# A change to a kernel

A Trainium2 kernel in raw Bass. Each change is traced through the code before it is run; then its result is given, and at the end why.

## The inputs

From the reference program:

~~~python
kernel_name = 'mk_adj_preln_d1_adj_256_b18c82'
_drawn_inputs = setup_inputs
def setup_inputs(seed: int = 0):
    np.random.seed(seed)
    _w = jnp.asarray
    def _rec_inputs():
        import jax
        import jax.numpy as jnp
        _gk = jax.random.key(seed)
        x = -0.000929 + 1 * jax.random.normal(jax.random.fold_in(_gk, 1), (8192, 256), jnp.float32)
        _w = (1.0 + jnp.arange(8192, dtype=jnp.float32)) ** -0.5
        _w = _w / _w.mean()
        _pij = jnp.clip(0.00195312 * _w[:, None] * _w[None, :], 0.0, 1.0)
        _a = jax.random.uniform(jax.random.fold_in(_gk, 2), (8192, 8192)) < _pij
        _a = jnp.logical_or(_a, jnp.eye(8192, dtype=bool))
        _af = _a.astype(jnp.float32)
        _af = _af * jax.random.uniform(jax.random.fold_in(_gk, 3), (8192, 8192), jnp.float32, 0.05, 1)
        adj = _af
        return x, adj
    x, adj = _rec_inputs()
    def _L0_gnn_setup():
        import jax, jax.numpy as jnp
        import numpy as np
        N = 4096
        IN = 256
        H = 8
        D = 32
        ALPHA = 0.2
        key = jax.random.key(seed)
        ks = jax.random.split(key, 9)
        xav = lambda k, sh: jax.random.normal(k, sh, jnp.float32) * np.float32(np.sqrt(2.0 / (sh[0] + sh[-1])))
        return {'x': jax.random.normal(ks[0], (N, IN), jnp.float32), 'adj_matrix': jax.random.uniform(ks[1], (N, N), jnp.float32), 'W': xav(ks[2], (H * D, IN)), 'We': xav(ks[3], (H, 1)), 'be': jnp.zeros((H,), jnp.float32), 'a_src': xav(ks[4], (H, D)), 'a_dst': xav(ks[5], (H, D)), 'Wr': xav(ks[6], (H * D, IN)), 'br': jnp.zeros((H * D,), jnp.float32)}
    _L0_gnn_all = _L0_gnn_setup()
    _L0_gnn_in = {k: v for k, v in _L0_gnn_all.items() if k in ('W', 'We', 'be', 'a_src', 'a_dst', 'Wr', 'br', )}
    del _L0_gnn_all
    return {
        "x": x,
        "adj": adj,
        "L0_gnn_W": _L0_gnn_in["W"],
        "L0_gnn_We": _L0_gnn_in["We"],
        "L0_gnn_be": _L0_gnn_in["be"],
        "L0_gnn_a_src": _L0_gnn_in["a_src"],
        "L0_gnn_a_dst": _L0_gnn_in["a_dst"],
        "L0_gnn_Wr": _L0_gnn_in["Wr"],
        "L0_gnn_br": _L0_gnn_in["br"],
    }
def setup_inputs(seed=0):
    import zlib
    import numpy as np
    out = dict(_drawn_inputs(seed))
    spreads = {'L0_gnn_be': (0.0, 2.0), 'L0_gnn_br': (0.0, 0.1)}
    factors = {'L0_gnn_We': 2.95, 'L0_gnn_a_src': 2.996}
    for name, (base, spread) in spreads.items():
        noise = np.random.default_rng([zlib.crc32(name.encode()), seed]).standard_normal(out[name].shape)
        drawn = base * np.exp(spread * noise) if base else spread * noise
        out[name] = jnp.asarray(drawn.astype(out[name].dtype))
    for name, factor in factors.items():
        out[name] = (out[name] * factor).astype(out[name].dtype)
    return out
~~~

## The kernel

This version passes the check below. Parts that the changes do not touch are left out, as marked.

~~~python
from contextlib import ExitStack
import numpy as np
import concourse.bass as bass
from concourse import mybir
ALU = mybir.AluOpType
ACT = mybir.ActivationFunctionType
F32 = mybir.dt.float32
U32 = mybir.dt.uint32
I32 = mybir.dt.int32
AX_X = mybir.AxisListType.X
P = 128
N = 8192
IN = 256
H = 8
D = 32
HD = H * D
TILES = N // P
UNITS = TILES // 2
ROW = HD + H
ALPHA = 0.2
EPS = 1e-5
NEG = -1e30
PAD = 8
JBITS = 17
LOW = (1 << JBITS) - 1
GSLOTS = 86
LANES = 4
PIECES = 8
PIECE = N // PIECES
FIRST = 1
HEAD = 9
WINDOWS = (((0, 8, 16),), ((8, 24, 8),), ((24, 48, 4), (48, 64, 2)), ((64, 128, 2),))
WINDOW_AT = ((0, 6144), (1, 6144), (0, 0), (1, 0))
WINDOW_K = (60, 37, 29, 22)
WINDOW_SEGS = (
    (0, 8, 16, 24, 32, 41, 50, 60, 70, 80, 91, 105, 119, 134, 149, 167, 186, 205, 226, 249, 272, 299, 326, 355, 386, 418,
     453, 491, 530, 571, 615, 661, 711, 765, 823, 888, 965, 992),
    (0, 8, 17, 29, 43, 60, 79, 100, 123, 158, 195, 234, 275, 317, 362, 424, 486, 551, 619, 704, 791, 881, 989, 1100, 1230,
     1359, 1513, 1676, 1853, 1920),
    (0, 8, 20, 33, 51, 75, 101, 131, 164, 201, 241, 284, 331, 382, 436, 493, 572, 657, 747, 841, 938, 1039, 1141, 1246,
     1353, 1467, 1605, 1745, 1894, 2046, 2213, 2380, 2555, 2772, 2990, 3212, 3441, 3701, 3965, 4235, 4509, 4795, 5085,
     5379, 5681, 5987, 6144),
    (0, 10, 28, 53, 78, 111, 155, 206, 263, 327, 399, 475, 560, 652, 750, 852, 962, 1080, 1201, 1333, 1472, 1615, 1764,
     1920, 2149, 2390, 2632, 2886, 3147, 3410, 3683, 3958, 4246, 4534, 4829, 5132, 5445, 5765, 6085, 6144))
WINDOW_EXACT = (4, 1, 1, 0)
NV = len(WINDOWS)
PARTS = max(n for rows in WINDOWS for _, _, n in rows)
ML = 2 * H
GROUPS = ((1, (75, 48, 39)),
          (4, (50, 32, 28, 24)),
          (8, (36, 26, 24, 22, 20, 18, 17, 15)),
          (16, (29, 20, 18, 16, 15, 14, 13, 11)),
          (24, (25, 17, 15, 14, 13, 12, 11, 9)),
          (32, (22, 15, 14, 13, 12, 11, 10, 8)),
          (40, (23, 15, 13, 12, 10, 9, 8, 7)),
          (48, (23, 13, 12, 11, 10, 9, 8, 7)),
          (56, (20, 13, 11, 10, 9, 8, 7, 6)))
SEGS = {1: (35, 2.3), 2: (26, 2.0), 3: (19, 2.0), 4: (17, 1.9), 8: (14, 2.1), 14: (12, 1.8), 16: (9, 2.0), 24: (9, 2.1), 32: (7, 2.0),
        48: (7, 1.6)}
FOUND = (7, 9, 10, 11, 14, 16, 18, 20, 21, 22)
LEAD = 13
LISTS = (WINDOW_K,) + tuple(ks for _, ks in GROUPS)
GMAX = max(len(ks) for ks in LISTS)
KLIST = max(ks[0] for ks in LISTS)
KMAX = 8 * (KLIST // 8 + 1)
VMAX = 8 * max([n for n, _ in SEGS.values()] + [len(b) - 1 for b in WINDOW_SEGS])
WIDE = max(len(ks) * (HEAD + 2 * ks[0]) for ks in LISTS)
VALID = max(len(ks) * ks[0] for ks in LISTS)
RANKS = max(len(ks) * (ks[0] + 1) for ks in LISTS)
OUTS = 4
LATE = 3
GROUP = 8
HALF = N // 2
class Source:
    def __init__(self, c, t, group, place):
        self.c, self.t, self.K, self.group, self.place = c, t, group.K, group, place
        self.rounds = self.K // 8 + 1
        if t is None:
            self.bounds, self.exact = WINDOW_SEGS[place], WINDOW_EXACT[place]
            self.buf, self.col = WINDOW_AT[place]
        else:
            self.shape = SEGS[max(a for a in SEGS if a <= t)]
            self.bounds, self.exact = segments(*self.shape), 0
            self.buf, self.col = c % 2, 0
        self.segs = len(self.bounds) - 1
    def windows(self):
        p = 0
        for r0, r1, n in WINDOWS[self.place]:
            for w in range(n):
                yield p, r0, r1, N * w * w // (n * n), N * (w + 1) * (w + 1) // (n * n)
                p += r1 - r0
class Unit:
    def __init__(self, u, K, group, place):
        self.u, self.K, self.group, self.place = u, K, group, place
        self.partial = group.t0 is None
        self.act_slots = 2 * K // 5
        self.parts = 2 if K < 30 else 3 if K < 40 else 8
    def dve_parts(self):
        n = self.K - self.act_slots
        cuts = [n * i // self.parts for i in range(self.parts + 1)]
        return list(zip(cuts[:-1], cuts[1:]))
    def slots(self, lo, hi):
        at, n = (self.ring + lo) % GSLOTS, hi - lo
        first = min(n, GSLOTS - at)
        return [(lo, at, first)] + ([(lo + first, 0, n - first)] if n > first else [])
    def slot(self, k):
        return self.slots(k, k + 1)[0][1]
class Group:
    def __init__(self, g, t0, ks, first):
        self.g, self.t0, self.ks, self.n, self.K = g, t0, ks, len(ks), ks[0]
        self.W, self.D = HEAD + 2 * ks[0], ks[0] + 1
        self.first, self.listed = first, first + self.n
def plan():
    sources, units, groups = [], [], []
    for g, (t0, ks) in enumerate(((None, WINDOW_K),) + GROUPS):
        group = Group(g, t0, ks, len(units))
        groups.append(group)
        for i, K in enumerate(ks):
            sources.append(Source(len(sources), None if t0 is None else t0 + i, group, i))
            units.append(Unit(len(units), K, group, i))
    found = [FOUND[u] if u < len(FOUND) else min(len(sources), u + LEAD) for u in range(len(units))]
    for group in groups[1:]:
        group.ranked_at = min(u for u in range(len(units)) if found[u] >= group.listed)
        group.placed_at = group.ranked_at + 1
        group.dealt_after = min(max(group.placed_at + 1, group.first - 3), group.first - 1)
        group.loaded_after = min(group.dealt_after + 1, group.first - 1)
        assert group.placed_at < group.dealt_after <= group.loaded_after < group.first
    groups[0].deal_seq, groups[0].load_seq = 0, NV
    at, owner, part_sums, acts, issued = 0, [None] * GSLOTS, 0, 0, NV + 1
    for un in units:
        un.ring = at
        un.free_at = [owner[un.slot(k)] for k in range(un.K)]
        un.parts_before, un.act_before = part_sums, acts
        for n, (lo, hi) in enumerate(un.dve_parts()):
            for k in range(lo, hi):
                owner[un.slot(k)] = ("part_sum", part_sums + n + 1)
        for k in range(un.K - un.act_slots, un.K):
            owner[un.slot(k)] = ("tile_sum", un.u + 1)
        part_sums += un.parts
        acts += un.act_slots
        at = (at + un.K) % GSLOTS
        un.gather_seq = issued
        issued += un.K
        if un.u >= LATE:
            done = units[un.u - LATE]
            done.store_seq = issued
            issued += 2 if done.partial else 1
        for group in groups[1:]:
            if group.dealt_after == un.u:
                group.deal_seq = issued
                issued += group.n
            if group.loaded_after == un.u:
                group.load_seq = issued
                issued += 1
    for un in units[-LATE:]:
        un.store_seq = issued
        issued += 1
    return sources, units, groups, found, issued
def segments(n, power):
    bounds = [0]
    for s in range(1, n + 1):
        bounds.append(max(bounds[-1] + 8, int(round(N * (s / n) ** power))))
    return bounds
def gat_kernel(nc, x, adj, W, We, be, a_src, a_dst, Wr, br, out):
    table = nc.dram_tensor("table", (N + PAD, ROW), F32, kind="Internal").ap()
    resid = nc.dram_tensor("resid", (N, HD), F32, kind="Internal").ap()
    dst_rows = nc.dram_tensor("dst_rows", (H, N), F32, kind="Internal").ap()
    own_scores = nc.dram_tensor("own_scores", (P, H), F32, kind="Internal").ap()
    part_out = nc.dram_tensor("part_out", (NV * P, HD), F32, kind="Internal").ap()
    part_ml = nc.dram_tensor("part_ml", (NV * P, ML), F32, kind="Internal").ap()
    with ExitStack() as ctx:
        sources, units, groups, found, issued = plan()
        lists = [nc.dram_tensor(f"lists{group.g}", (group.n * P, group.W), F32, kind="Internal").ap() for group in groups]
        def sb(name, shape, dt=F32):
            return ctx.enter_context(nc.sbuf_tensor(name, shape, dt))
        def sem(name):
            return ctx.enter_context(nc.semaphore(name))
        banks = ctx.enter_context(nc.psum_tensor("banks", [P, 8, 512], F32))
# ... lines 179 to 203 left out
        stage, dealt = (arena[:, GSLOTS * ROW + i * 2 * WIDE:GSLOTS * ROW + (i + 1) * 2 * WIDE].rearrange(
            "p (b w) -> p b w", b=2) for i in range(2))
        work = sb("work", [P, max(5 * VMAX + 4 * KMAX, 2 * TILES * D)])
        val8, idx8, jpad, key_lo, key_hi = (work[:, i * VMAX:(i + 1) * VMAX] for i in range(5))
        idx8, jpad, key_lo, key_hi = (w.bitcast(U32) for w in (idx8, jpad, key_lo, key_hi))
# ... lines 209 to 215 left out
        def spare(width):
            left[0] += width
            assert left[0] <= 2 * TILES * D
            return work[:, left[0] - width:left[0]]
        numbers = spare(KLIST + 1)
        limits = spare(len(LISTS) * (KLIST + 1)).rearrange("p (g d) -> p g d", d=KLIST + 1)
        valid = spare(VALID)
        degree = sb("degree", [P, GMAX])
# ... lines 224 to 242 left out
        def part(width):
            at[0] += width
            return gflat[:, at[0] - width:at[0]]
# ... lines 246 to 253 left out
        br_all = part(HD)
        window_base = [part(8 * so.segs) for so in sources[:NV]]
        window_u = part(NV).bitcast(U32)
        window_no, window_sq, row_no, steps3 = (part(n) for n in (NV, NV, 1, 8))
        stat = part(4 * 12).rearrange("p (u b n) -> p u b n", u=4, b=2)
        mv = part(4 * 4).rearrange("p (u b n) -> p u b n", u=4, b=2)
        nmean = part(4 * 2).rearrange("p (u b) -> p u b", u=4)
        rstd = part(4 * 2).rearrange("p (u b) -> p u b", u=4)
        sdev = part(4 * 2).rearrange("p (u b) -> p u b", u=4)
        assert at[0] <= GSLOTS * ROW
        bias_m = gflat[:, 0:N]
        dst_bc = gflat[:, N:2 * N]
        u_sb = [adj_sb[:, 1, :], gflat[:, 2 * N:3 * N]]
        a_t = adj_sb[:, 0, :]
        pt_sb = [pre[:, 0, 0:512], pre[:, 1, 0:512], w_all[:, 0, 0:512], w_all[:, 1, 0:512]]
        h_sb = [work[:, 0:TILES * D], work[:, TILES * D:2 * TILES * D]]
        ot_sb = sb("ot_sb", [D, 2, P])
        umax = sb("umax", [P, 2])
        ushift = sb("ushift", [P, 2])
        uleak = sb("uleak", [P, 2])
        nmax = sb("nmax", [P, 2])
        uden2 = sb("uden2", [P, 2, 2])
        uden = sb("uden", [P, 2])
        urec = sb("urec", [P, 2])
        dres = prob[:, 0, 0:HD]
        dout = prob[:, 0, HD:2 * HD]
        comb = adj_sb[:, 1, 0:PARTS * HD].rearrange("p (w n) -> p w n", w=PARTS)
        comb_ml = adj_sb[:, 1, PARTS * HD:PARTS * (HD + ML)].rearrange("p (w n) -> p w n", w=PARTS)
        comb_at = [PARTS * (HD + ML)]
        def comb_part(width):
            comb_at[0] += width
            return adj_sb[:, 1, comb_at[0] - width:comb_at[0]]
        comb_w = comb_part(PARTS * H).rearrange("p (w h) -> p w h", w=PARTS)
        comb_max, comb_sum, comb_rec = (comb_part(H) for _ in range(3))
        comb_out = comb_part(HD)
        S = {n: sem(n) for n in (
            "ones_set", "held", "ident_set", "blk_zero", "blk_in", "w_in", "small_in", "wt_done", "wt_copied",
            "x_in0", "x_in1", "x_in2", "x_in3", "x_free", "bn_done", "mv_done", "sd_done", "eps_set", "nmean_done", "rstd_done", "hn_done", "hnT_ps", "hnT_done",
            "proj_done", "hd_copied", "s_done", "res_done", "br_added",
            "hd_out0", "hd_out1", "res_out0", "res_out1", "pad_set",
            "window_zero", "window_in0", "window_in1", "window_in2", "window_in3", "window_step", "own_out", "own_in",
            "window_or", "ids_set", "comb_clear", "comb_in", "comb_maxed", "comb_shift", "comb_exp", "comb_mul", "comb_summed", "comb_inv",
            "comb_weight", "comb_scaled", "comb_done", "comb_out", "pad_out", "base_set",
            "lower_set", "consts_set",
            "adj_in00", "adj_in01", "adj_in10", "adj_in11", "maxed", "scanned", "jshift", "masked_keys", "keyed", "sorted_",
            "dec", "decoded", "pre_done", "flag_a", "flag_b",
            "headed", "validated", "counted", "compared", "above_summed", "rank_ps", "rank_picked", "rank_added", "ranked",
            "over_a", "over_b", "over_c",
            "landed0", "landed1", "landed2", "landed3", "z1", "z2", "z3", "z_ready", "exped", "summed_p", "recip",
            "weighted", "part_sum", "tile_sum", "evac",
            "fl_t", "fl_max", "fl_row", "fl_ready", "gr_ready", "act_weighted", "d_rows",
            "d_adj", "d_free", "d_mask", "d_ot", "d_oT", "d_dst0", "d_dst1", "d_w", "d_h0", "d_h1", "d_acc", "d_u1", "d_m1", "d_m2", "d_m", "d_leak", "d_own", "d_src", "d_exp",
            "d_tr", "d_ev", "d_used", "d_pv", "d_sum", "d_rec", "d_fin", "d_res", "d_out")}
        def hold(eng, semaphore, value):
            eng.wait_ge(semaphore, value)
            eng.sem_inc(S["held"], 1)
        def flagged_tiles(eng, body):
            with eng.Fori(0, TILES // GROUP) as gr:
                some = eng.value_load(group_row[0:1, bass.ds(gr, 1)], min_val=0, max_val=1)
                with eng.If(some > 0):
                    with eng.Fori(0, GROUP) as r:
                        t = gr * GROUP + r
                        flag = eng.value_load(flag_row[0:1, bass.ds(t, 1)], min_val=0, max_val=1)
                        with eng.If(flag > 0):
                            body(eng, t)
        def landed(eng, seq):
            for lane in range(LANES):
                if seq > lane:
                    eng.wait_ge(S[f"landed{lane}"], 16 * ((seq - lane + LANES - 1) // LANES))
        def record(un):
            return dealt[:, un.group.g % 2, un.place * un.group.W:(un.place + 1) * un.group.W]
        def staged(so):
            return stage[:, so.group.g % 2, so.place * so.group.W:(so.place + 1) * so.group.W]
        def pairs(rec, K):
            return rec[:, HEAD:HEAD + 2 * K].rearrange("p (k two) -> p k two", two=2)
        def listed(eng, un):
            landed(eng, un.group.load_seq + 1)
        def own_head(group):
            if group.t0 is None:
                return ids[:, 0:NV], window_scores[:, :, :], window_flags[:, :]
            rows = slice(group.t0, group.t0 + group.n)
            return ids[:, rows], s_all[:, rows, :], flags[:, rows]
        segs_before = [sum(so.segs for so in sources[:c]) for c in range(len(sources))]
        def scans_of(so, n):
            return sum(lo < (n + 1) * PIECE for lo in so.bounds[:-1])
        def loads_before(so):
            return sum(o.t is not None and o.buf == so.buf for o in sources[:so.c])
        last_find = min(u for u in range(len(units)) if found[u] == len(sources))
        comb_clear_at, comb_shift_at, comb_out_at, comb_store_at = (last_find + i for i in (0, 2, 3, 5))
        load_adj = lambda t: adj[bass.ts(t, P), :]
        by_unit = lambda a, u: a[bass.ts(u, 2 * P), :].rearrange("(b p) n -> p b n", p=P)
        block = ctx.enter_context(nc.Block())
        @block.sync
        def _(sp):
# ... lines 348 to 359 left out
            def load_x(u):
                if u >= 4:
                    sp.wait_ge(S["x_free"], u - 3)
                sp.dma_start(x_sb[:, u % 4, :, :], by_unit(x, u)).then_inc(S[f"x_in{u % 4}"], 16)
# ... lines 364 to 366 left out
            for k in range(NV):
                so = sources[k]
                for p, r0, r1, c0, c1 in so.windows():
                    sp.dma_start(adj_sb[p:p + r1 - r0, so.buf, so.col:so.col + c1 - c0], adj[r0:r1, c0:c1]
# ... lines 371 to 376 left out
            for k in range(NV):
                for p, r0, r1, c0, c1 in sources[k].windows():
                    sp.dma_start(window_scores[p:p + r1 - r0, k, :], own_scores[r0:r1, :]).then_inc(S["own_in"], 16)
            for u in range(8, UNITS):
                load_x(u)
            for so in sources[NV:]:
                c, b = so.c, so.buf
                for n in range(PIECES):
                    cols = slice(n * PIECE, (n + 1) * PIECE)
                    lane = S[f"adj_in{b}{n % 2}"]
                    sp.wait_ge(S["scanned"], segs_before[c - 2] + scans_of(sources[c - 2], n))
                    if n >= 2:
                        sp.wait_ge(lane, 16 * (loads_before(so) * (PIECES // 2) + n // 2))
                    sp.dma_start(adj_sb[:, b, cols], load_adj(so.t)[:, cols]).then_inc(lane, 16)
            landed(sp, units[NV - 1].store_seq + 2)
            sp.wait_ge(S["comb_clear"], 2)
            base = 0
# ... lines 394 to 429 left out
        def _(pool):
# ... lines 431 to 438 left out
            for (n, power), base in seg_base.items():
                bounds = segments(n, power)
                for s in range(n):
                    last = pool.memset(base[:, 8 * s:8 * s + 8], float((bounds[s] + PAD) << JBITS))
            for so in sources[:NV]:
                for n in range(so.segs):
                    last = pool.memset(window_base[so.c][:, 8 * n:8 * n + 8], float((so.bounds[n] + PAD) << JBITS))
# ... lines 446 to 477 left out
            def turn(seq):
                if seq >= LANES:
                    pool.wait_ge(S[f"landed{seq % LANES}"], 16 * (seq // LANES))
                return S[f"landed{seq % LANES}"]
            def gather(un):
                rec = pairs(record(un), un.K).bitcast(U32)
# ... lines 484 to 513 left out
            def deal(group):
                pool.wait_ge(S["ranked"], group.g + 1)
                for i in range(group.n):
                    lane = turn(group.deal_seq + i)
                    pool.indirect_dma_start(
                        lists[group.g][:, :], bass.IndirectOffsetOnAxis(ap=rank[:, group.g % 2, i:i + 1], axis=0),
                        stage[:, group.g % 2, i * group.W:(i + 1) * group.W], None,
                        bounds_check=group.n * P - 1, oob_is_err=False).then_inc(lane, 16)
            def load_dealt(group):
                landed(pool, group.deal_seq + group.n)
                if group.g >= 2:
                    before = groups[group.g - 2]
                    landed(pool, units[before.first + before.n - 1].store_seq + (2 if before.t0 is None else 1))
                    pool.wait_ge(S["pre_done"], before.first + before.n)
                lane = turn(group.load_seq)
                pool.dma_start(dealt[:, group.g % 2, 0:group.n * group.W].rearrange("p (n w) -> p n w", n=group.n),
                               lists[group.g].rearrange("(n p) w -> p n w", p=P)).then_inc(lane, 16)
# ... lines 531 to 550 left out
        def _(dve):
# ... lines 552 to 585 left out
            def normalize(u, q):
                dve.wait_ge(S[f"x_in{q}"], 16 * (u // 4) + 16)
                for b in range(2):
                    last = v.bn_stats(stat[:, q, b, :], x_sb[:, q, b, :])
                last.then_inc(S["bn_done"], 1)
                dve.wait_ge(S["bn_done"], u + 1)
                for b in range(2):
                    last = v.bn_aggr(mv[:, q, b, :], stat[:, q, b, :])
                last.then_inc(S["mv_done"], 1)
                dve.wait_ge(S["mv_done"], u + 1)
                v.tensor_scalar(nmean[:, q, :], mv[:, q, :, 0], -1.0, None, ALU.mult).then_inc(S["nmean_done"], 1)
            def scales(u, q):
                dve.wait_ge(S["sd_done"], u + 1)
                v.reciprocal(rstd[:, q, :], sdev[:, q, :]).then_inc(S["rstd_done"], 1)
# ... lines 600 to 612 left out
            sorted_before = [2 * sum(so.rounds for so in sources[:c]) for c in range(len(sources))]
            def scan(c, first, end):
                so = sources[c]
                b, bounds = so.buf, so.bounds
                a = adj_sb[:, b, so.col:so.col + bounds[-1]]
                def index(s):
                    dve.wait_ge(S["maxed"], segs_before[c] + s + 1)
                    v.max_index(idx8[:, 8 * s:8 * s + 8], val8[:, 8 * s:8 * s + 8],
                                a[:, bounds[s]:bounds[s + 1]]).then_inc(S["scanned"], 1)
                for s in range(first, end):
                    if so.t is None:
                        dve.wait_ge(S[f"window_in{c}"], 16 * sum(1 for _ in so.windows()))
                    else:
                        pieces, before = -(-bounds[s + 1] // PIECE), loads_before(so)
                        for lane in range(2):
                            if pieces > lane:
                                dve.wait_ge(S[f"adj_in{b}{lane}"], 16 * (before * (PIECES // 2) + (pieces - lane + 1) // 2))
                    v.max(val8[:, 8 * s:8 * s + 8], a[:, bounds[s]:bounds[s + 1]]).then_inc(S["maxed"], 1)
                    if s:
                        index(s - 1)
                if end == so.segs:
                    index(so.segs - 1)
            def keys(c):
                so = sources[c]
                VN = 8 * so.segs
                base = window_base[c] if so.t is None else seg_base[so.shape][:, :]
                v.tensor_reduce(flag8[:, :], val8[:, 8 * so.exact:VN].rearrange("p (s e) -> p s e", e=8)[:, :, 7],
                                AX_X, ALU.max).then_inc(S["flag_a"], 1)
                dve.wait_ge(S["scanned"], segs_before[c] + so.segs)
                v.scalar_tensor_tensor(out=jpad[:, 0:VN], in0=idx8[:, 0:VN], scalar=float(1 << JBITS),
# ... lines 643 to 654 left out
            def find(c):
                scan(c, 0, sources[c].segs)
                keys(c)
            def sort_step(c, m):
# ... lines 659 to 664 left out
                if m % 2 == 0:
                    v.max(sl, kl)
                    v.max(sh, kh).then_inc(S["sorted_"], 1)
                elif q < so.rounds - 1:
                    v.match_replace(kl, sl, kl, 0.0)
# ... lines 670 to 688 left out
            def count(group):
# ... lines 690 to 696 left out
                if group.t0 is None:
                    dve.wait_ge(S["own_in"], 16 * sum(1 for so in sources[:NV] for _ in so.windows()))
                v.tensor_copy(rec[:, :, 0].bitcast(U32), own_ids)
                v.tensor_copy(rec[:, :, 1:HEAD], own_s).then_inc(S["headed"], 1)
                dve.wait_ge(S["decoded"], group.listed)
                places = rec[:, :, HEAD:].bitcast(U32).rearrange("p n (k two) -> p n k two", two=2)[:, :, :, 0]
                v.tensor_scalar(va, places, 0.0, None, ALU.is_gt).then_inc(S["validated"], 1)
                dve.wait_ge(S["validated"], g + 1)
                v.tensor_reduce(degree[:, 0:n], va, AX_X, ALU.add).then_inc(S["counted"], 1)
# ... lines 706 to 711 left out
            def place(group):
# ... lines 713 to 720 left out
                dve.wait_ge(S["over_a"], g + 1)
                v.tensor_reduce(over[:, :], excess[:, 0:D], AX_X, ALU.max).then_inc(S["over_b"], 1)
                dve.wait_ge(S["rank_added"], g + 1)
                v.tensor_copy(rank[:, g % 2, 0:n], rank_f[:, 0:n]).then_inc(S["ranked"], 1)
# ... lines 725 to 728 left out
            def softmax_step(un, m):
# ... lines 730 to 735 left out
                if m == 0:
                    landed(dve, un.gather_seq + K)
                    dve.wait_ge(S["pre_done"], u + 1)
                    for k, at, n in un.slots(0, K):
                        last = v.tensor_tensor(zv[:, k:k + n, :], zv[:, k:k + n, :], gath[:, at:at + n, HD:ROW], ALU.add)
                    last.then_inc(S["z1"], 1)
                elif m == 1:
                    dve.wait_ge(S["z1"], u + 1)
                    v.scalar_tensor_tensor(out=z, in0=z, scalar=ALPHA, in1=z, op0=ALU.mult, op1=ALU.max
                                           ).then_inc(S["z2"], 1)
                elif m == 2:
                    dve.wait_ge(S["z2"], u + 1)
                    v.tensor_reduce(row_max, zh, AX_X, ALU.max).then_inc(S["z3"], 1)
                elif m == 3:
                    dve.wait_ge(S["z3"], u + 1)
                    v.tensor_tensor(zv, zv, row_max.unsqueeze(1).to_broadcast([P, K, H]), ALU.subtract
                                    ).then_inc(S["z_ready"], 1)
                elif m == 5:
                    dve.wait_ge(S["exped"], u + 1)
                    v.tensor_reduce(row_sum, prh, AX_X, ALU.add).then_inc(S["summed_p"], 1)
                elif m == 6:
                    dve.wait_ge(S["summed_p"], u + 1)
                    v.reciprocal(rinv[:, b, :], row_sum).then_inc(S["recip"], 1)
            def weight(un):
                dve.wait_ge(S["exped"], un.u + 1)
                for lo, hi in un.dve_parts():
                    for k, at, n in un.slots(lo, hi):
                        gv = gath[:, at:at + n, 0:HD].rearrange("p k (h d) -> p k h d", d=D)
                        pb = prob[:, un.u % 2, k * H:(k + n) * H].rearrange("p (k h) -> p k h", h=H)
                        last = v.tensor_tensor(gv, gv, pb.unsqueeze(3).to_broadcast([P, n, H, D]), ALU.mult)
                    last.then_inc(S["weighted"], 1)
            def evacuate(un):
                u = un.u
                dve.wait_ge(S["tile_sum"], u + 1)
                dve.wait_ge(S["recip"], u + 1)
                if u >= OUTS:
                    landed(dve, units[u - OUTS].store_seq + (2 if units[u - OUTS].partial else 1))
                v.tensor_tensor(out_sb[:, u % OUTS, :].rearrange("p (h d) -> p h d", d=D),
                                ps_sum[:, u % 2, :].rearrange("p (h d) -> p h d", d=D),
                                rinv[:, u % 2, :].unsqueeze(2).to_broadcast([P, H, D]), ALU.mult).then_inc(S["evac"], 1)
            def combine_clear():
                v.memset(adj_sb[:, 1, 0:PARTS * (HD + ML)], 0.0).then_inc(S["comb_clear"], 1)
                dve.wait_ge(S["comb_clear"], 1)
                v.memset(comb_ml[:, :, 0:H], NEG).then_inc(S["comb_clear"], 1)
            def combine_shift():
                dve.wait_ge(S["comb_in"], 16 * 2 * sum(len(rows) for rows in WINDOWS))
                v.tensor_reduce(comb_max, comb_ml[:, :, 0:H].rearrange("p w h -> p h w"), AX_X, ALU.max
                                ).then_inc(S["comb_maxed"], 1)
                dve.wait_ge(S["comb_maxed"], 1)
                v.tensor_tensor(comb_w, comb_ml[:, :, 0:H], comb_max.unsqueeze(1).to_broadcast([P, PARTS, H]), ALU.subtract
                                ).then_inc(S["comb_shift"], 1)
# ... lines 787 to 803 left out
            def windows_beside(u):
# ... lines 805 to 807 left out
                if u < 2 or c >= NV:
                    return
                segs, steps = sources[c].segs, 2 * sources[c].rounds
                if m < 4:
                    scan(c, segs * m // 4, segs * (m + 1) // 4)
# ... lines 813 to 829 left out
            dve.wait_ge(S["over_c"], 1)
            v.tensor_reduce(flags[:, 0:1], window_flags[:, :], AX_X, ALU.max).then_inc(S["window_or"], 1)
            done_finds = NV
            for un in units:
                while done_finds < found[un.u] - 1:
                    find(done_finds)
                    for m in range(2 * sources[done_finds].rounds):
                        sort_step(done_finds, m)
                    decode(done_finds)
                    done_finds += 1
                c = done_finds if done_finds < found[un.u] else None
                steps = 0 if c is None else 2 * sources[c].rounds
                if c is not None:
                    find(c)
                for m in range(max(steps, 7)):
                    if m < steps:
                        sort_step(c, m)
                    softmax_step(un, m)
                weight(un)
                if c is not None:
                    decode(c)
                    done_finds += 1
                if un.u:
                    evacuate(units[un.u - 1])
                for group in groups[1:]:
                    if group.placed_at == un.u:
                        place(group)
                    if group.ranked_at == un.u:
# ... lines 858 to 862 left out
                if un.u == comb_out_at:
                    combine_out()
            evacuate(units[-1])
            dve.wait_ge(S["fl_t"], 1)
            v.tensor_reduce(flagT[:, :], ps_flag[0:TILES, 0:P], AX_X, ALU.max).then_inc(S["fl_max"], 1)
            dve.wait_ge(S["fl_row"], 1)
            v.tensor_scalar(flag_row[:, :], ps_flag_row[0:1, 0:TILES], 0.0, None, ALU.is_gt).then_inc(S["fl_ready"], 1)
            dve.wait_ge(S["fl_ready"], 1)
            v.tensor_reduce(group_row[:, :], flag_row[:, :].rearrange("p (g r) -> p g r", r=GROUP), AX_X, ALU.max
                            ).then_inc(S["gr_ready"], 1)
            done = dve.alloc_register("dense_dve")
            dve.reg_mov(done, 0)
            dve.wait_ge(S["gr_ready"], 1)
            def dense_tile(dve, t):
# ... lines 877 to 880 left out
                    def scores(g, h, b):
                        u = [u_sb[b][:, r * HALF:(r + 1) * HALF] for r in range(2)]
                        def leak(r):
                            v.scalar_tensor_tensor(out=u[r], in0=u[r], scalar=ALPHA, in1=u[r],
                                                   op0=ALU.mult, op1=ALU.max).then_inc(S["d_leak"], 1)
                        hold(dve, S["d_pv"], g + 1)
                        v.tensor_scalar(u[0], a_t[:, 0:HALF], we_all[:, bass.ds(h, 1)],
# ... lines 888 to 893 left out
                        for r in range(2):
                            hold(dve, S["d_src"] if r else S["d_own"], g + 1)
                            hold(dve, S["d_w"], g * 2 + (r + 1))
                            v.tensor_tensor_reduce(u[r], u[r], dst_bc[:, r * HALF:(r + 1) * HALF], 1.0, -3e38,
                                                   ALU.add, ALU.max, umax[:, r:r + 1]).then_inc(S["d_u1"], 1)
                        dve.wait_ge(S["d_u1"], g * 2 + 3)
                        leak(0)
                        dve.wait_ge(S["d_u1"], g * 2 + 4)
                        v.tensor_tensor(ushift[:, b:b + 1], umax[:, 0:1], umax[:, 1:2], ALU.max).then_inc(S["d_m1"], 1)
                        dve.wait_ge(S["d_m1"], g + 1)
                        v.scalar_tensor_tensor(out=uleak[:, b:b + 1], in0=ushift[:, b:b + 1], scalar=ALPHA,
                                               in1=ushift[:, b:b + 1], op0=ALU.mult, op1=ALU.max
                                               ).then_inc(S["d_m2"], 1)
                        dve.wait_ge(S["d_m2"], g + 1)
                        v.tensor_scalar(nmax[:, b:b + 1], uleak[:, b:b + 1], -1.0, None, ALU.mult
                                        ).then_inc(S["d_m"], 1)
                        leak(1)
                    def finish(g, h, b):
                        dve.wait_ge(S["d_exp"], g * 2 + 2)
                        v.tensor_tensor(uden[:, b:b + 1], uden2[:, b, 0:1], uden2[:, b, 1:2], ALU.add
                                        ).then_inc(S["d_sum"], 1)
                        dve.wait_ge(S["d_sum"], g + 1)
                        v.reciprocal(urec[:, b:b + 1], uden[:, b:b + 1]).then_inc(S["d_rec"], 1)
                        dve.wait_ge(S["d_rec"], g + 1)
                        dve.wait_ge(S["d_oT"], g + 1)
                        v.scalar_tensor_tensor(out=dout[:, bass.ts(h, D)], in0=ps_out[:, b, :],
                                               scalar=urec[:, b:b + 1], in1=dres[:, bass.ts(h, D)],
                                               op0=ALU.mult, op1=ALU.add).then_inc(S["d_fin"], 1)
                    hold(dve, S["d_res"], n * 16 + 16)
                    G = n * H
# ... lines 924 to 936 left out
        def _(act):
            s = nc.scalar
            act.wait_ge(S["eps_set"], 1)
            def centre(u, q):
                act.wait_ge(S["nmean_done"], u + 1)
                if not isinstance(u, int) or u >= 2:
                    act.wait_ge(S["hnT_ps"], u - 1)
                for b in range(2):
                    last = s.activation(hn[:, q % 2, b, :], x_sb[:, q, b, :], ACT.Relu, bias=nmean[:, q, b:b + 1])
                last.then_inc(S["hn_done"], 1)
            def deviation(u, q):
                s.activation(sdev[:, q, :], mv[:, q, :, 1], ACT.Sqrt, bias=eps[:, :]).then_inc(S["sd_done"], 1)
            def turned(u, q):
                act.wait_ge(S["hnT_ps"], u + 1)
                s.activation(hnT[:, q % 2, :, :], ps_hnT[:, q % 2, :, :], ACT.Copy).then_inc(S["hnT_done"], 1)
            def copies(u, q):
                act.wait_ge(S["proj_done"], u + 1)
                if not isinstance(u, int) or u >= 2:
                    half = u // 2 if isinstance(u, int) else u >> 1
                    act.wait_ge(S[f"hd_out{q % 2}"], half * 16)
                    act.wait_ge(S["s_done"], u - 1)
                act.wait_ge(S["rstd_done"], u + 1)
                for b in range(2):
                    last = s.activation(hd_sb[:, q % 2, b, :], ps_hd[:, q % 2, b, :], ACT.Copy,
                                        scale=rstd[:, q, b:b + 1])
                last.then_inc(S["hd_copied"], 1)
            for u in range(UNITS):
                centre(u, u % 4)
                deviation(u, u % 4)
                if u:
                    turned(u - 1, (u - 1) % 4)
                if u >= 2:
                    copies(u - 2, (u - 2) % 4)
            turned(UNITS - 1, 3)
            copies(UNITS - 2, 2)
            copies(UNITS - 1, 3)
            def prepare(un):
                K, b = un.K, un.u % 2
                rec = record(un)
                listed(act, un)
                if un.u >= 2:
                    act.wait_ge(S["exped"], un.u - 1)
                pv = pre[:, b, 0:K * H].rearrange("p (k h) -> p h k", h=H)
                for h in range(H):
                    last = s.activation(pv[:, h, :], pairs(rec, K)[:, :, 1], ACT.Identity,
                                        scale=we_all[:, h:h + 1], bias=rec[:, 1 + h:2 + h])
                last.then_inc(S["pre_done"], 1)
            def exps(un):
                u, K, b = un.u, un.K, un.u % 2
                act.wait_ge(S["z_ready"], u + 1)
                if u >= 2:
                    act.wait_ge(S["act_weighted"], units[u - 1].act_before)
                s.activation(prob[:, b, 0:K * H], pre[:, b, 0:K * H], ACT.Exp).then_inc(S["exped"], 1)
                act.wait_ge(S["exped"], u + 1)
                for k in range(K - un.act_slots, K):
                    for h in range(H):
                        g = gath[:, un.slot(k), h * D:(h + 1) * D]
                        last = s.activation(g, g, ACT.Copy, scale=prob[:, b, k * H + h:k * H + h + 1])
                    last.then_inc(S["act_weighted"], 1)
            prepare(units[0])
            for un in units:
                if un.u + 1 < len(units):
                    prepare(units[un.u + 1])
                exps(un)
                if un.u == comb_shift_at:
                    act.wait_ge(S["comb_shift"], 1)
                    s.activation(comb_w, comb_w, ACT.Exp).then_inc(S["comb_exp"], 1)
            done = act.alloc_register("dense_act")
            act.reg_mov(done, 0)
            act.wait_ge(S["gr_ready"], 1)
            def dense_tile(act, t):
                    n = act.snap(done)
                    def edge_scores(g, h, b):
                        hold(act, S["d_pv"], g + 1)
                        half = slice(HALF, N)
                        s.activation(u_sb[b][:, half], a_t[:, half], ACT.Identity, scale=we_all[:, bass.ds(h, 1)],
                                     bias=s_all[:, bass.ds(t, 1), bass.ds(h, 1)].rearrange("p a h -> p (a h)")
                                     ).then_inc(S["d_src"], 1)
                    def exponentials(g, b, r):
                        act.wait_ge(S["d_leak"], g * 2 + (r + 1))
                        act.wait_ge(S["d_m"], g + 1)
                        u = u_sb[b][:, r * HALF:(r + 1) * HALF]
                        s.activation(u, u, ACT.Exp, bias=nmax[:, b:b + 1], accum_out=uden2[:, b, r:r + 1]
                                     ).then_inc(S["d_exp"], 1)
                    def sums_out(g, b):
                        act.wait_ge(S["d_acc"], g + 1)
                        s.activation(ot_sb[:, b, :], ps_acc[:, b, :], ACT.Copy).then_inc(S["d_ot"], 1)
                    def head(g, h, b, first=False, last=False):
                        exponentials(g, b, 0)
                        if not first:
                            sums_out(g - 1, 1 - b)
                        for q in range(16):
                            if q == 2 and not last:
                                edge_scores(g + 1, h + 1, 1 - b)
                            if q == 6:
                                exponentials(g, b, 1)
                            act.wait_ge(S["d_tr"], g * 16 + (q + 1))
                            act.wait_ge(S["d_used"], g * 16 + (q + 1))
                            s.activation(pt_sb[q % 4], ps_pt[q % 4], ACT.Copy).then_inc(S["d_ev"], 1)
                    G = n * H
                    act.wait_ge(S["d_adj"], n * 16 + 16)
                    edge_scores(G, 0, 0)
                    head(G, 0, 0, first=True)
                    with act.Fori(0, H // 2 - 1) as hp:
                        for h in (1, 2):
                            head(G + hp * 2 + h, hp * 2 + h, h % 2)
                    head(G + 7, 7, 1, last=True)
# ... lines 1044 to 1051 left out
        def _(pe):
# ... lines 1053 to 1067 left out
            def turn(u, q):
                pe.wait_ge(S["hn_done"], u + 1)
                for b in range(2):
                    for c in range(2):
                        last = m.transpose(ps_hnT[:, q % 2, b, c * P:(c + 1) * P],
                                           hn[:, q % 2, b, c * P:(c + 1) * P], ident[:, :])
                last.then_inc(S["hnT_ps"], 1)
            def maps(u, q):
                pe.wait_ge(S["hnT_done"], u + 1)
                if not isinstance(u, int) or u >= 2:
                    pe.wait_ge(S["hd_copied"], u - 1)
                    pe.wait_ge(S["res_done"], u - 1)
# ... lines 1080 to 1113 left out
            def ranks(group):
# ... lines 1115 to 1121 left out
                for i in range(n):
                    m.matmul(rv[:, i, :], ones[:, :], above_sum[:, 0:D], start=False, stop=False)
                    for j in range(i):
                        m.matmul(rv[:, i, :], ones[:, :], same[:, j * D:(j + 1) * D], start=False,
                                 stop=(i == n - 1 and j == i - 1))
                m.matmul(ps_above[:, 0:D], ones[:, :], above_sum[:, 0:D], start=True, stop=True
                         ).then_inc(S["rank_ps"], 1)
            pe.wait_ge(S["hd_copied"], UNITS)
            ranks(groups[0])
            for un in units:
                tile_sums(un)
                for group in groups[1:]:
                    if group.ranked_at == un.u:
                        ranks(group)
            pe.wait_ge(S["over_c"], len(groups))
            pe.wait_ge(S["flag_b"], len(sources))
            pe.wait_ge(S["window_or"], 1)
            m.transpose(ps_flag[0:TILES, 0:P], flags[:, :], ident[:, :]).then_inc(S["fl_t"], 1)
# ... lines 1140 to 1147 left out
            def dense_tile(pe, t):
                    n = pe.snap(done)
                    def turn_back(g, b):
                        hold(pe, S["d_ot"], g + 1)
                        m.transpose(ps_out[:, b, :], ot_sb[:, b, :], ident[0:D, 0:D]).then_inc(S["d_oT"], 1)
                    def head(h, b, landed, first=False):
                        g = n * H + h
                        pe.wait_ge(S[f"d_h{b}"], n * (16 * H // 2) + landed)
                        hv = h_sb[b][:, :].rearrange("p (c d) -> p c d", d=D)
                        def weighted(q):
                            pe.wait_ge(S["d_ev"], g * 16 + (q + 1))
                            for r in range(4):
                                last = m.matmul(ps_acc[:, b, :], hv[:, 4 * q + r, :],
                                                pt_sb[q % 4][:, r * P:(r + 1) * P], start=(q == 0 and r == 0),
                                                stop=(q == 15 and r == 3))
                            return last.then_inc(S["d_used"], 1)
                        for q in range(16):
# ... lines 1165 to 1169 left out
                            last.then_inc(S["d_tr"], 1)
                            if q == 1 and not first:
                                turn_back(g - 1, 1 - b)
                            if q >= 2:
# ... lines 1174 to 1178 left out
                        pe.sem_inc(S["d_acc"], 1)
                    head(0, 0, 16, first=True)
                    with pe.Fori(0, H // 2 - 1) as hp:
                        head(hp * 2 + 1, 1, hp * 16 + 16)
# ... lines 1183 to 1187 left out
_INS = ["x", "adj", "L0_gnn_W", "L0_gnn_We", "L0_gnn_be", "L0_gnn_a_src", "L0_gnn_a_dst", "L0_gnn_Wr", "L0_gnn_br"]
_OUTS = [((N, HD), "float32")]
def kernel(**inputs):
# ... lines 1191 to 1196 left out
    for name in _INS:
        a = _np.ascontiguousarray(inputs[name])
        arrays[f"in_{name}_dram"] = a
        args.append(nc.dram_tensor(f"in_{name}_dram", a.shape, _mybir.dt.from_np(a.dtype), kind="ExternalInput").ap())
    for i, (shape, dtype) in enumerate(_OUTS):
        dt = _mybir.dt.from_np(_np.dtype(dtype))
        args.append(nc.dram_tensor(f"out_{i}_dram", shape, dt, kind="ExternalOutput").ap())
# ... lines 1204 to 1208 left out
~~~

## The check

Each version is built for the chip and then run in the instruction-level simulator with its race detector on. The run must end, and the outputs must be finite and agree with the reference within bounds. A version can fail by a data race, a semaphore race, a deadlock, NaN or inf, wrong values, a read of memory that it has not written, or a refusal by the build. The simulator fills memory that was never written with NaN and refuses most reads of bytes that still belong to an earlier tile.

## Change 1, to the kernel above

~~~diff
--- before.py
+++ after.py
@@ -24,7 +24,7 @@
 JBITS = 17
 LOW = (1 << JBITS) - 1
 GSLOTS = 86
-LANES = 4
+LANES = 5
 PIECES = 8
 PIECE = N // PIECES
 FIRST = 1
@@ -57,8 +57,11 @@
           (56, (20, 13, 11, 10, 9, 8, 7, 6)))
 SEGS = {1: (35, 2.3), 2: (26, 2.0), 3: (19, 2.0), 4: (17, 1.9), 8: (14, 2.1), 14: (12, 1.8), 16: (9, 2.0), 24: (9, 2.1), 32: (7, 2.0),
         48: (7, 1.6)}
-FOUND = (7, 9, 10, 11, 14, 16, 18, 20, 21, 22)
-LEAD = 13
+FOUND = (8, 11, 12, 14, 16, 18, 21, 24, 26, 28, 30, 31, 32, 33, 34, 35, 37, 38, 38, 39,
+         40, 41, 42, 43, 45, 46, 46, 47, 48, 49, 50, 50, 51, 53, 53, 54, 55, 56, 57, 58,
+         58, 59, 60, 61, 62, 63, 63, 63, 64, 65, 65, 66, 67)
+DEAL_AHEAD = (0, 1, 3, 2, 3, 5, 3, 8, 7, 3)
+LOAD_AHEAD = (0, 1, 1, 1, 2, 4, 2, 4, 2, 2)
 LISTS = (WINDOW_K,) + tuple(ks for _, ks in GROUPS)
 GMAX = max(len(ks) for ks in LISTS)
 KLIST = max(ks[0] for ks in LISTS)
@@ -118,13 +121,13 @@
         for i, K in enumerate(ks):
             sources.append(Source(len(sources), None if t0 is None else t0 + i, group, i))
             units.append(Unit(len(units), K, group, i))
-    found = [FOUND[u] if u < len(FOUND) else min(len(sources), u + LEAD) for u in range(len(units))]
+    found = [FOUND[u] if u < len(FOUND) else len(sources) for u in range(len(units))]
     for group in groups[1:]:
         group.ranked_at = min(u for u in range(len(units)) if found[u] >= group.listed)
         group.placed_at = group.ranked_at + 1
-        group.dealt_after = min(max(group.placed_at + 1, group.first - 3), group.first - 1)
-        group.loaded_after = min(group.dealt_after + 1, group.first - 1)
-        assert group.placed_at < group.dealt_after <= group.loaded_after < group.first
+        group.dealt_after = min(max(group.placed_at, group.first - DEAL_AHEAD[group.g]), group.first - 1)
+        group.loaded_after = min(max(group.dealt_after, group.first - LOAD_AHEAD[group.g]), group.first - 1)
+        assert group.placed_at <= group.dealt_after <= group.loaded_after < group.first
     groups[0].deal_seq, groups[0].load_seq = 0, NV
     at, owner, part_sums, acts, issued = 0, [None] * GSLOTS, 0, 0, NV + 1
     for un in units:
@@ -299,7 +302,7 @@
             "dec", "decoded", "pre_done", "flag_a", "flag_b",
             "headed", "validated", "counted", "compared", "above_summed", "rank_ps", "rank_picked", "rank_added", "ranked",
             "over_a", "over_b", "over_c",
-            "landed0", "landed1", "landed2", "landed3", "z1", "z2", "z3", "z_ready", "exped", "summed_p", "recip",
+            "landed0", "landed1", "landed2", "landed3", "landed4", "z1", "z2", "z3", "z_ready", "exped", "summed_p", "recip",
             "weighted", "part_sum", "tile_sum", "evac",
             "fl_t", "fl_max", "fl_row", "fl_ready", "gr_ready", "act_weighted", "d_rows",
             "d_adj", "d_free", "d_mask", "d_ot", "d_oT", "d_dst0", "d_dst1", "d_w", "d_h0", "d_h1", "d_acc", "d_u1", "d_m1", "d_m2", "d_m", "d_leak", "d_own", "d_src", "d_exp",
@@ -995,9 +998,12 @@
                     last.then_inc(S["act_weighted"], 1)
             prepare(units[0])
             for un in units:
-                if un.u + 1 < len(units):
-                    prepare(units[un.u + 1])
+                following = units[un.u + 1] if un.u + 1 < len(units) else None
+                if following and following.group is un.group:
+                    prepare(following)
                 exps(un)
+                if following and following.group is not un.group:
+                    prepare(following)
                 if un.u == comb_shift_at:
                     act.wait_ge(S["comb_shift"], 1)
                     s.activation(comb_w, comb_w, ACT.Exp).then_inc(S["comb_exp"], 1)
~~~

### Trace

1. The hunks in order.
 - `LANES = 5`: changes `turn`, `landed`, and which `landed*` semaphore every counted Pool DMA uses.
 - `FOUND` becomes a list of 53 values and `LEAD` goes. `DEAL_AHEAD` and `LOAD_AHEAD` are new. They touch the order of `find`/`decode` on VectorE.
 - `plan()`: `found` falls back to `len(sources)`. `dealt_after` and `loaded_after` use the new tables, and the assert is relaxed. They touch `stage`, `dealt`, `rank` and the sequence numbers.
 - `"landed4"` is added to the semaphores.
 - ScalarE: `prepare` of a unit that opens a new group moves behind `exps(un)`. It touches `pre`, `pre_done` and `exped`.

2. Lane arithmetic. Before the unit loop the plan gives seqs 0..3 to deal(g0) and 4 to load(g0) (`deal_seq, load_seq = 0, NV`), and `issued` starts at 5. With five lanes seq 4 uses `landed4` and needs no earlier turn. Seq 5 waits `landed0 >= 16`. `landed(eng, 5)`: for lane 4, (5-4+4)//5 = 1, so 16. For lane 0, (5+4)//5 = 1. `landed(eng, 6)`: lane 0 gives 2, lane 4 gives (6-4+4)//5 = 1. The formula counts exactly the seqs below the bound. The Trainium skill's DMA page wants one semaphore per in-flight DMA, because two in flight can fill each other's count. `turn` waits for the previous DMA of the lane in full, so no lane has two in flight. Whether `store` (left out) names its lanes through `turn` is not visible.

3. Is there room for another semaphore? The names add up to 136 before the change and 137 after. The Trainium skill's overview gives the 256 on the core, of which some are reserved. Likely closed.

4. Sizes of the plan. Units are 4+3+4+7*8 = 67, and so are the sources. `FOUND` has 20+20+13 = 53 entries, never decreases, and ends at 67 for u=52; later units get 67. All 67 sources are found. Group firsts are 0,4,7,11,19,27,35,43,51,59 and `listed` is 4,7,11,19,27,35,43,51,59,67.
 For g1..g9:
 - ranked_at 0,1,6,9,15,23,32,41,52
 - placed_at 1,2,7,10,16,24,33,42,53
 - dealt_after 3,4,9,16,22,32,35,44,56
 - loaded_after 3,6,10,17,23,33,39,49,57
 The assert holds for each; g1 is 1 <= 3 <= 3 < 4. The build accepts the plan.

5. Can `load_dealt` wait on a store that Pool has not issued yet? It waits for the store of the last unit of group g-2, and that store is issued at that unit plus `LATE` = 3. For g2: unit 3, stored at 6, loaded at 6. In the plan the store is numbered before the load within the unit. For g3: unit 6, at 9, load 10. For g4: 10, 13, 17. For g5: 18, 21, 23. For g6: 26, 29, 33. For g7: 34, 37, 39. For g8: 42, 45, 49. For g9: 50, 53, 57. Only g2 is tight, and it closes by the plan's order. The accompanying `pre_done` wait for g2 is 4; `prepare(units[3])` is in the same group as unit 2, so it precedes `exps(2)`. Closed, given that the left-out Pool loop follows the plan.

6. Does g1, dealt and loaded at unit 3, hang? `deal` waits `ranked >= 2`, which `place(g1)` raises at the end of VectorE unit 1. `load_dealt` then waits `landed(pool, deal_seq + 3)`, for DMAs already issued if the deal comes first, as in the plan. The Pool loop's lines are left out. The three list DMAs land before their reload, which is what the skill asks for a DMA that reads another's output.

7. Reuse of `stage`: `decode` of group g writes the half that deal(g-2) reads.
 - Source 7 (g2) is decoded at u=0 behind `weight(units[0])`. That needed gather 0, hence load(g0), hence deal(g0) landed.
 - Source 11 (g3) is decoded at u=2 (`found` goes 11 to 12), but deal(g1) is issued at Pool unit 3. Nothing in the new positions orders these, so an explicit wait is needed. `decode` is left out; the printed lines neither show nor exclude it, and no fault can be claimed from it.
 - Source 35 (g6) is decoded at the head of u=16, deal(g4) at Pool unit 16: the same question.
 The rest depends on such a wait, so it must be tested for a cycle.

8. If VectorE waits at u=2 for deal(g1), can Pool reach it? Ring starts are unit 0 at 0, unit 1 at 60, unit 2 at 11, unit 3 at 40. Unit 3 takes 40..61: 40..59 belonged to unit 0, and 60,61 are k=0,1 of unit 1, its first part sum. Both units are weighted before u=2 finishes its work. Store 0 needs `evacuate(units[0])`, called at u=1. `ranked` is raised at u=1. None of these depends on decode(11). No cycle.

9. Same test for source 35. Starts: unit 12 at 50, 13 at 76, 14 at 14, 15 at 36, 16 at 56. Unit 16 takes 56..73, all owned by unit 12. Store 13 follows evac 13 at u=14. place(g4) was at u=10. Pool reaches deal(g4) without weight(16). Source 27 at u=9: gather 9 takes 48..75, owned by units 6 and 7; store 6 follows evac at u=7; place(g3) at u=7. Source 19 at u=6 needs deal(g2) at Pool 4, whose gather takes 62..85 and 0..50, owned by units 1, 2 and 3. Source 43 comes at u=24 against deal 22, source 51 at u=33 against 32, source 59 at u=42 against 35. None closes a cycle.

10. `rank` and the rank PSUM. place(g3) at u=7 overwrites g1's ranks, read by deal at Pool 3. If decode(11) waits for that deal, the write is ordered; further, weight(4) before it needed load(g1), which waited on the deal. So this closes by itself. place(g4) at u=10 likewise follows load(g2) through weight(7). New is that place(g1) and count(g2) meet in unit 1; the group loop visits g1 first, so place comes before count. PE's `ranks(groups[2])` is behind tile_sums(1), and its waits are left out.

11. ScalarE order. At un=3, `exps(3)` runs, then `prepare(4)`, which waits for load(g1) and `exped >= 3`. VectorE unit 3 needs `pre_done >= 4`, set by `prepare(3)` before `exps(2)`. `exps(3)` needs `z_ready >= 4`, not unit 4's record. The next trip finds following=5 in the same group, so prepare(5) waits `exped >= 4`, already met. `pre` keeps one increment per unit in order; at the last unit `following` is None. Moving it removes a wait ahead of `exps`; it adds none.

12. Combination. `last_find` = 52, so clear 52, shift 54, out 55, store 57. Source 65, the last in `adj_sb` buffer 1, is found by u=51, before the clear. ScalarE at 54 has following 55 in the same group, then waits `comb_shift`, which VectorE raises independently of later exps. Part stores of units 0..3 were issued by Pool unit 6, so SP's `landed` wait is met. SP refills are keyed on `scanned`, which follows the find order and not the unit number. Closed.

13. Forecast. Lanes, plan, loads, ScalarE order and combination all close. The riskiest access is decode(11)'s write of `stage` half 1 at u=2 ahead of deal(g1). Its guard would be in the left-out decode; if it waits, step 8 shows that the wait is met by the `ranked` of u=1 and slots of units 0 and 1. No printed line gives a fault, so a pass is forecast, with a data race there as the residual risk.

Verdict before the run: it passes the check (chance of passing: 83 in 100).

### Result

The version passed the check. It also gave the right result on a Trainium2 chip.

## Why change 1 passed

A near version deadlocked:

~~~text
DeadlockException: Deadlock detected!
simulate(): machine quiescent with 40 timeline(s) still parked — deadlock:
  Core 0: PL waits for an instruction of its own.
  The program has branches, so an instruction said to be still to come may never run.
  Core 0: PL is stuck at I-3444 (EventSemaphore, just before kernel.py:532): landed0 (Sem186) is 928 and must be >= 1072. PL I-3447 (DMACopy, kernel.py:532) would add 16, 
~~~

From that version to this one:

~~~diff
--- before.py
+++ after.py
@@ -62,5 +62,5 @@
          58, 59, 60, 61, 62, 63, 63, 63, 64, 65, 65, 66, 67)
 DEAL_AHEAD = (0, 1, 3, 2, 3, 5, 3, 8, 7, 3)
-LOAD_AHEAD = (0, 1, 2, 1, 2, 4, 2, 4, 2, 2)
+LOAD_AHEAD = (0, 1, 1, 1, 2, 4, 2, 4, 2, 2)
 LISTS = (WINDOW_K,) + tuple(ks for _, ks in GROUPS)
 GMAX = max(len(ks) for ks in LISTS)
~~~

The tightest place is the reload of group 2's list. After its wait for the deal, `load_dealt` calls `landed(pool, units[before.first + before.n - 1].store_seq + ...)`, so group 2 waits for the stores of unit 3. Pool issues those itself, `LATE` = 3 units later, at unit 6. `LOAD_AHEAD[2]` = 1 gives `loaded_after` = min(max(4, 7-1), 6) = 6, and in that unit `plan()` numbers the store before the load.

With 2 in that entry the load falls at unit 5, before the store. The message fits by count. By then 5 + 271 gathers + 6 part stores + 4 for group 1's deal and load + 4 for group 2's deal give `load_seq` = 290. Lane 0 has had 58 DMAs, 16*58 = 928. `units[3].store_seq` becomes 330, so `landed(pool, 332)` asks lane 0 for 16*67 = 1072. I-3447 would add 16 and sits behind the wait; seq 290 is on lane 0, and line 532, counted from the marks of the left-out lines plus the 3 lines the change adds above it, is the `pool.dma_start` of `load_dealt`, so it is the reload itself. Pool waits for its own later instructions.

The deciding rule comes from the code and the message: a queue must not wait for a count that only its later instructions supply. The relaxed assert compares only `placed_at`, deal, load and `first`, so it accepts 5 as well as 6.

The trace in hindsight. The forecast was right. Step 5 decided it: it tested `load_dealt` against the store of the last unit of group g-2, found "Only g2 is tight", and closed it by the numbering of store before load at unit 6. It did not say that one unit earlier hangs. The 136 and 137 semaphore names, the 53 `FOUND` entries, the plan's units and the ring starts all hold. Steps 2, 5, 6, 7 and 10 rested partly on left-out lines of `store`, the Pool loop, `decode` and `ranks`. The run settles that decode(11) against deal(g1) raises no race in the simulator; its guard is still not printed. The chip run gave the right result.

To carry over. When a change moves a load on a queue that also issues the stores the load waits for, compute for each group the unit of the load and of the store it needs, and check the order in the unit where they meet; an assert on the load's own neighbours does not cover this.
